# A change to a kernel

A Trainium2 kernel in raw Bass. Each change is traced through the code before it is run; then its result is given, and at the end why.

## The inputs

The reference program's inputs, by name, type and shape:

~~~text
L0_attn_u: float32 [2, 512, 256]
L0_attn_in_proj_kernel: float32 [256, 1288]
L0_attn_conv1d_weight: float32 [768, 4]
L0_attn_conv1d_bias: float32 [768]
L0_attn_dt_bias: float32 [8]
L0_attn_A_log: float32 [8]
L0_attn_D: float32 [8]
L0_attn_norm_weight: float32 [512]
L0_attn_out_proj_kernel: float32 [512, 256]
L0_ffn_in_gamma: float32 [256]
L0_ffn_in_beta: float32 [256]
L0_ffn_agg_w: float32 [256, 256]
L0_ffn_agg_b: float32 [256]
L0_ffn_pn_gamma: float32 [256]
L0_ffn_pn_beta: float32 [256]
L0_ffn_d1_w: float32 [256, 1024]
L0_ffn_d1_b: float32 [1024]
L0_ffn_d2_w: float32 [1024, 256]
L0_ffn_d2_b: float32 [256]
L0_ffn_bc_w: float32 [256, 256]
L0_ffn_bc_b: float32 [256]
L0_ffn_gate_w: float32 [256, 256]
L0_ffn_gate_b: float32 [256]
L0_ffn_out_gamma: float32 [256]
L0_ffn_out_beta: float32 [256]
~~~

## The kernel

This version passes the check below. Parts that the changes do not touch are left out, as marked.

~~~python
from contextlib import ExitStack
import concourse.bass as bass
from concourse import mybir
F32 = mybir.dt.float32
BF16 = mybir.dt.bfloat16
F32R = mybir.dt.float32r
AX = mybir.AxisListType
ALU = mybir.AluOpType
ACT = mybir.ActivationFunctionType
P = 128
def macaron_program(nc: bass.Bass, a, out):
    NB, L, D = a["u"].shape
    KT = D // P
    NT = NB * L // P
    NC = L // P
    DI, CW = a["out_proj"].shape[0], a["conv_w"].shape[1]
    NH = a["D"].shape[0]
# ... lines 18 to 21 left out
    H = a["d1_w"].shape[1]
    HT = H // P
    STEPS = 4
    PAIRS = NT // 2
    LAST = [NC * (b + 1) - 1 for b in range(NB)]
    ORDER = [3, 0, 7, 1, 2, 4, 5, 6]
    EPS_LN, EPS_FFN = 1e-5, 1e-6
    with ExitStack() as ctx:
        def sb(name, shape, dt=F32):
            return ctx.enter_context(nc.sbuf_tensor(name, shape, dt))
        def sem(name):
            return ctx.enter_context(nc.semaphore(name))
# ... lines 34 to 37 left out
        bank = [x[:, :] for x in banks]
        x_sb = [sb(f"x{n}", [P, NT, D]) for n in range(3)]
        x_sb.append(x_sb[0])
        xn = sb("xn", [P, NT, D])
        NI = a["in_proj"].shape[1]
        with ExitStack() as in_proj_only:
            xnT = in_proj_only.enter_context(nc.sbuf_tensor("xnT", [P, 2, KT, NT * P], F32R))
            w_in = in_proj_only.enter_context(nc.sbuf_tensor("w_in", [P, 2, KT, NI], F32R))
# ... lines 46 to 63 left out
        ones_r = sb("ones_r", [P, P], F32R)
        mhalf = sb("mhalf", [P, 1])
        w_out = sb("w_out", [P, XT, D])
        w_gate = sb("w_gate", [P, KT, D])
# ... lines 68 to 72 left out
        gate_b_parts = sb("gate_b_parts", [P, D], F32R)
        gam = sb("gam", [P, D])
        bet = sb("bet", [P, D])
# ... lines 76 to 86 left out
        def col(name):
            g, at, n = row_at[name]
            return cols[g][:, at:at + n]
# ... lines 90 to 100 left out
        LN_TILES = [g[1] for g in LN]
# ... lines 102 to 134 left out
        c1 = sb("c1", [P, HT])
        c1_half = sb("c1_half", [P, HT])
# ... lines 137 to 148 left out
        raw = [flat_xc[:, q * KT * H // 2:(q + 1) * KT * H // 2] for q in range(4)]
        xnT1 = flat_xc[:, 2 * KT * H:2 * KT * H + KT * NT * P].rearrange("p (t n) -> p t n", t=KT)
        AT_IN, AT_MEAN, AT_VAR, AT_DOWN, HW = 0, 8, 24, 32, 8
        def part(q, c):
            w = (w_d1, w_d2)[q // 2][:, c, :, :].rearrange("p t n -> p (t n)")
            n = KT * H // 2
            return w[:, q % 2 * n:(q % 2 + 1) * n]
# ... lines 156 to 176 left out
        raw_in = E_Sd[:, 0:KT * NI].rearrange("p (t n) -> p t n", t=KT)
# ... lines 178 to 181 left out
        after = sb("after", [P, P])
# ... lines 183 to 188 left out
        w_rest = [xt[:, 2 * q:2 * q + 2, :].rearrange("p t n -> p (t n)") for q in range(4)]
# ... lines 190 to 195 left out
        ld_xl, ld_agg, ld_gate, ld_bc, ld_aff, ld_head, ld_in, ld_conv, ld_out = map(
            sem, "ld_xl ld_agg ld_gate ld_bc ld_aff ld_head ld_in ld_conv ld_out".split())
        ld_rows = [sem(f"ld_rows{g}") for g in range(2)]
        ld_x = [sem(f"ld_x{b}") for b in range(NB)]
        ld_d = [sem(n) for n in ("ld_d1_first", "ld_d1_second", "ld_d2_first", "ld_d2_second")]
        consts_zeroed, consts_done, gamma_ready, beta_ready, out_scaled = map(
            sem, "consts_zeroed consts_done gamma_ready beta_ready out_scaled".split())
        rows_T, cols_ready = map(sem, "rows_T cols_ready".split())
        bn_done, ag_done, ve_done, rstd_done, nb_done, nb_in_done, xn_first, xn_mamba, xn2_done, xnn_done = map(
            sem, "bn_done ag_done ve_done rstd_done nb_done nb_in_done xn_first xn_mamba xn2_done xnn_done".split())
        last_ve_done, last_rstd_done = map(sem, "last_ve_done last_rstd_done".split())
# ... lines 207 to 213 stand in the diff
            sem, "last_ps agg_ps c0_done th0_done mean0_ps mu_done".split())
        th_done, sq_done, sq_left, sq_lo, t_left, t_lo, mean_ps, moments_done, m2_done, vs_done, rs_done, gWm_done, hc_done = map(
            sem, "th_done sq_done sq_left sq_lo t_left t_lo mean_ps moments_done m2_done vs_done rs_done gWm_done hc_done".split())
        c1_ps, gW_done, c1_done, h_ps, hs_done, hb_done, gelu_done, h_left, h_lo = map(
            sem, "c1_ps gW_done c1_done h_ps hs_done hb_done gelu_done h_left h_lo".split())
        d2_ps, rep_done, bc_ps, bc_b_done = map(sem, "d2_ps rep_done bc_ps bc_b_done".split())
        ob_done, o_done, og_done, xb_first, xb_done, x_done = map(sem, "ob_done o_done og_done xb_first xb_done x_done".split())
        dt_ps, dt_v, dt_n, dt_e, dt_l, dt_done, ea_done, dA_done, cs_ps, cs_done, rest_done, exps_done, wd_done = map(
            sem, "dt_ps dt_v dt_n dt_e dt_l dt_done ea_done dA_done cs_ps cs_done rest_done exps_done wd_done".split())
        proj_ps, tap0_done, conv_done, xc_done, z_ps, sz_done = map(
            sem, "proj_ps tap0_done conv_done xc_done z_ps sz_done".split())
        ones_r_done, gate_b_done, rows_zeroed = map(sem, "ones_r_done gate_b_done rows_zeroed".split())
        row_of, csT_ps, cs_hi_done, cs_rows_done, mov_done, stat_done = map(
            sem, "row_of csT_ps cs_hi_done cs_rows_done mov_done stat_done".split())
        seg_ready, E_done, M_done, G_ps, Bt_ps, Bt_done = map(
            sem, "seg_ready E_done M_done G_ps Bt_ps Bt_done".split())
# ... lines 230 to 268 left out
        def _(sp):
            def load_rows(g, names):
                for name in names:
                    _, at, n = row_at[name]
# ... lines 273 to 299 left out
        def _(pool):
# ... lines 301 to 312 left out
            def inv_root(dst, src, n):
                return pool.tensor_tensor(dst, src, mhalf[:, 0:1].to_broadcast([P, n]), ALU.pow)
            def ln_rstd(k):
                pool.wait_ge(ve_done, k + 1)
                n = slice(bn_before[k], bn_before[k + 1])
                inv_root(rstd[:, n], ve[:, n], len(LN_TILES[k])).then_inc(rstd_done, 1)
            def thought_rstd(n):
                pool.wait_ge(vs_done, n + 2)
                inv_root(rs[:, :], vs[:, :], NB).then_inc(rs_done, 1)
            def add_beta(x, part):
                pool.wait_ge(beta_ready, 1)
# ... lines 324 to 344 stand in the diff
                pool.tensor_tensor(seg_mov[:, g, :, :], cs_rows[:, g, :].unsqueeze(1).to_broadcast([P, NH, P]),
                                   head_of_row[:, :].unsqueeze(2).to_broadcast([P, NH, P]), ALU.mult).then_inc(mov_done, 1)
            def seg_stationary(g):
# ... lines 348 to 350 left out
                pool.tensor_tensor(seg_stat[:, QT * g:QT * (g + 1), :], cs_hi[:, g, :].bitcast(F32).unsqueeze(1).to_broadcast([P, QT, P]),
                                   tile_of_row[:, :].unsqueeze(2).to_broadcast([P, QT, P]), ALU.mult).then_inc(stat_done, 1)
            def per_head(dst, src, w):
                return pool.tensor_tensor(dst.rearrange("p (h q) -> p h q", h=NH), src.rearrange("p (h q) -> p h q", h=NH),
                                          w.unsqueeze(2).to_broadcast([P, NH, HD]), ALU.mult)
# ... lines 356 to 363 left out
            def scale_w_out():
                pool.wait_ge(ld_out, 16)
                pool.wait_ge(cols_ready, 2)
                for t in range(XT):
                    pool.tensor_scalar(w_out[:, t, :], w_out[:, t, :], col("norm_w")[:, t:t + 1], None, ALU.mult).then_inc(out_scaled, 1)
# ... lines 369 to 380 left out
            def tile_beta(p):
                pool.wait_ge(xn2_done, p + 1)
                add_beta(x_sb[2], slice(ORDER[p], ORDER[p] + 1))
            def add_xn2(p):
# ... lines 385 to 403 stand in the diff
            x_scaled(1)
            seg_stationary(0)
            seg_stationary(1)
# ... lines 407 to 461 left out
        def _(act):
            for name in ("pn_gamma", "pn_beta"):
                _, at, n = row_at[name]
# ... lines 465 to 467 left out
            def turn(r, g):
                n = PAIRS * r + g
                act.wait_ge(xnT_ps, n + 1)
                dst, done = (xnT1, xnT_done) if r == 0 else (xnT[:, 0, :, :], xnT_hi)
                act.activation(dst[:, :, 2 * P * g:2 * P * (g + 1)], bank[n % 2].rearrange("p (t n) -> p t n", t=KT),
                               ACT.Copy).then_inc(done, 1)
            def gate(i):
                act.wait_ge(gate_ps, i + 1)
                act.activation(sg[:, i, :], bank[(2, 3, 6, 7)[i % 4]][:, 0:D], ACT.Tanh, scale=0.5).then_inc(sg_done, 1)
# ... lines 477 to 491 left out
            def in_hi(t):
                act.wait_ge(ld_in, 16)
                act.activation(w_in[:, 0, t, :], raw_in[:, t, :], ACT.Copy).then_inc(w_in_hi, 1)
            def first_pair(g):
                at = bn_before[g]
                act.wait_ge(nb_in_done, g + 1)
                for n, i in enumerate(PAIR[g]):
                    act.activation(xn[:, i, :], x_sb[0][:, i, :], ACT.Identity, bias=nb_in[:, i:i + 1], scale=rstd[:, at + n:at + n + 1])\
                       .then_inc(xn_first, 1)
            def halve_affine():
                act.wait_ge(ld_aff, all_of(2))
                act.activation(gam[:, :], gam[:, :], ACT.Copy, scale=0.5).then_inc(gamma_ready, 1)
                act.activation(bet[:, :], bet[:, :], ACT.Copy, scale=0.5).then_inc(beta_ready, 1)
            act.wait_ge(consts_zeroed, 6)
            act.activation(warm[:, :], mhalf[:, :], ACT.Gelu).then_inc(warm_done, 1)
            act.activation(ones_r[:, :], ones[:, :], ACT.Copy).then_inc(ones_r_done, 1)
# ... lines 508 to 511 left out
            hi(2)
            hi(3)
            mid(2)
# ... lines 515 to 530 stand in the diff
                for n, i in enumerate(PAIR[g]):
                    act.wait_ge(nb_done, g + 1)
                    act.activation(xn[:, i, :], x_sb[1][:, i, :], ACT.Identity, bias=nb[:, i:i + 1], scale=rstd[:, at + n:at + n + 1])\
                       .then_inc(xn_mamba, 1)
            def tap0(n):
# ... lines 536 to 541 left out
                act.activation(cv[:, n % 3, :], bank[(2, 3, 4)[n % 3]], ACT.Identity,
                               bias=col("conv_b")[:, ct:ct + 1], scale=conv_w[:, ct, CW - 1:CW]).then_inc(tap0_done, 1)
# ... lines 544 to 581 left out
            def evac_xnT2(p):
# ... lines 583 to 586 left out
                act.activation(xnT2[:, p % 2, :, :], bank[1][:, 0:D].rearrange("p (t n) -> p t n", t=KT), ACT.Copy)\
                   .then_inc(xnT2_done, 1)
            def gate2(p):
                act.wait_ge(gate2_ps, p + 1)
                act.activation(sg[:, ORDER[p], :], bank[2 + p % 2][:, 0:D], ACT.Tanh, scale=0.5).then_inc(sg2_done, 1)
            def square(p):
                i = ORDER[p]
                act.wait_ge(u_done, p + 1)
                if p >= 1:
# ... lines 596 to 609 stand in the diff
            normalise_pair(1)
            turn(1, 0)
            turn(1, 1)
# ... lines 613 to 617 left out
            turn(1, 2)
# ... lines 619 to 622 left out
            turn(1, 3)
# ... lines 624 to 705 left out
        def _(pe):
# ... lines 707 to 709 left out
            def turn_rows(g):
                pe.wait_ge(ld_rows[g], all_of(len(ROWS[g])))
                pe.transpose(bank[g][:, 0:n_rows[g]], rows[g], ident[0:n_rows[g], 0:n_rows[g]]).then_inc(rows_T, 1)
            def after_last_reader(b, kind, n):
                uses = BANK_USES[b]
                at = uses.index((kind, n))
                if at > 0:
                    last, m = uses[at - 1]
                    pe.wait_ge(*{"turn": (xnT_lo, m + 1), "x": (xt_done, m + 1), "sums": (cs_rows_done, 1), "z": (sz_done, m + 1),
                                 "state": (S_done, m + 1), "G": (M_done, m + 1), "yoff": (yo_done, offs(m) + 1), "y": (yd_done, m + 1),
                                 "u": (uT_done, m + 1), "out": (x2_done, m + 1), "xn": (xnT2_done, m + 1)}[last])
            def turn(r, g):
                n = PAIRS * r + g
                if r == 1:
                    after_last_reader(g % 2, "turn", g)
                if 2 <= n < PAIRS + 2:
                    pe.wait_ge(xnT_done, n - 1)
                if r == 1:
                    pe.wait_ge(xn_mamba, 2 * g + 2)
                else:
                    pe.wait_ge(xn_first, 2 * g + 2)
                for i in PAIR[g]:
                    for t in range(KT):
# ... lines 733 to 740 stand in the diff
                elif i == 2:
# ... lines 742 to 753 stand in the diff
                pe.wait_ge(xl_done, 1)
                for t in range(KT):
                    last = average(AT_MEAN, t, xcol[:, t, :])
                last.then_inc(xl_ps, 1)
                turn_rows(0)
# ... lines 759 to 770 left out
            def thought_agg(f):
# ... lines 772 to 778 left out
                for m in range(KT):
                    at = m * (NB + 1)
                    for t in range(KT):
                        last = pe.matmul(bank[4][:, at:at + width], w_agg[:, t, m * P:(m + 1) * P], xg[:, t, 0:width],
                                         start=(t == 0), stop=(t == KT - 1))
                last.then_inc(agg_ps, 1)
            def first_mean(f):
                pe.wait_ge(th0_done, NB + f)
# ... lines 787 to 799 stand in the diff
                if n == 0:
                    pe.wait_ge(centre_done, 4)
                    pe.wait_ge(rows_zeroed, 3)
# ... lines 803 to 823 stand in the diff
                    for t in range(KT):
                        pe.matmul(both[:, m * 3 * NB:(m + 1) * 3 * NB], centre[:, 0 if t == m else 1, :], T_high[:, t, 0:3, :], start=False, stop=False)
            def down(f, s):
# ... lines 827 to 833 stand in the diff
                            last = pe.matmul(bank[5][:, AT_DOWN + m * 3 * NB:AT_DOWN + (m + 1) * 3 * NB], w_d2[:, c, t, m * P:(m + 1) * P],
                                             H_high[:, t, :, :], start=False, stop=(m == KT - 1 and c == 2 and t == HT - 1))
                last.then_inc(d2_ps, 1)
            def spread_bias(f):
                pe.wait_ge(ld_bc, all_of(2))
# ... lines 839 to 869 stand in the diff
                    dst = bank[5][:, i * 2 * NH:(i + 1) * 2 * NH]
                    for t in range(KT):
                        pe.matmul(dst, xnT[:, 0, t, tok], w_in[:, :, t, base:base + NH], start=(t == 0), stop=False)
                        last = pe.matmul(dst[:, 0:NH], xnT[:, 1, t, tok], w_in[:, 0, t, base:base + NH], start=False, stop=(t == KT - 1))
                    last.then_inc(dt_ps, 1)
            PARTS = ((0, 0), (0, 1), (1, 0))
            def project(n):
                b, ct = divmod(n, CT)
                if n < 2:
                    pe.wait_ge(sg_done, 5 + n)
                elif n == 2:
# ... lines 881 to 887 stand in the diff
                        last = pe.matmul(bank[(2, 3, 4)[n % 3]], w_in[:, w, t, DI + ct * P:DI + (ct + 1) * P], xnT[:, x, t, b * L:(b + 1) * L],
                                         start=(t == 0 and w + x == 0), stop=(t == KT - 1 and w == 1))
                last.then_inc(proj_ps, 1)
            def gate_z(n):
# ... lines 892 to 898 stand in the diff
                    for x, w in PARTS:
                        last = pe.matmul(bank[6 + n % 2], xnT[:, x, t, i * P:(i + 1) * P], w_in[:, w, t, 0:DI],
# ... lines 901 to 989 left out
            def gate2(p):
# ... lines 991 to 995 left out
                dst = bank[2 + p % 2][:, 0:D]
                for t in range(KT):
# ... lines 998 to 1012 stand in the diff
            turn(1, 1)
            dt_products((2 * 0, 2 * 0 + 1))
# ... lines 1015 to 1019 left out
            turn(1, 2)
# ... lines 1021 to 1023 left out
            turn(1, 3)
# ... lines 1025 to 1145 left out
        def _(dve):
            def ln_stats(k, src, wait):
                tiles = LN_TILES[k]
                at = bn_before[k]
                for n, i in enumerate(tiles):
                    wait(i)
                    dve.bn_stats(bn[:, at + n, :], src(n, i)).then_inc(bn_done, 1)
                for n, i in enumerate(tiles):
                    dve.wait_ge(bn_done, at + n + 1)
                    dve.bn_aggr(mv[:, at + n, :], bn[:, at + n, :]).then_inc(ag_done, 1)
                dve.wait_ge(ag_done, bn_before[k + 1])
                dve.tensor_scalar(ve[:, at:bn_before[k + 1]], mv[:, at:bn_before[k + 1], 1], LN_EPS[k], None, ALU.add).then_inc(ve_done, 1)
            def normalise(k, n, src, dst):
                at = bn_before[k] + n
                return dve.tensor_scalar(dst, src, mv[:, at, 0:1], rstd[:, at:at + 1], ALU.subtract, ALU.mult)
            wide = lambda v: v.unsqueeze(2).to_broadcast([P, v.shape[1], NB])
            def without_high(q, at, to):
                dve.wait_ge(w_hi, q + 1)
                if q < KT:
                    dve.scalar_tensor_tensor(out=w_rest[q][:, at:to], in0=raw[q][:, at:to], scalar=col("pn_gamma")[:, q:q + 1],
# ... lines 1166 to 1174 stand in the diff
                dve.wait_ge(cols_ready, g + 1)
            over_t = lambda v: v.unsqueeze(1).to_broadcast([P, KT, NB])
            agg_out = bank[4][:, 0:KT * (NB + 1)].rearrange("p (t c) -> p t c", t=KT)
            def centring():
                dve.wait_ge(consts_done, 3)
                dve.tensor_copy(ident_b[:, :], ident[:, :]).then_inc(centre_done, 1)
                dve.tensor_tensor(centre[:, 0, :], ident[:, :], avg[:, :], ALU.subtract).then_inc(centre_done, 1)
                dve.tensor_scalar(centre[:, 1, :], avg[:, :], -1.0, None, ALU.mult).then_inc(centre_done, 1)
                dve.tensor_copy(centre[:, 2, :], avg[:, :]).then_inc(centre_done, 1)
            def last_columns():
# ... lines 1185 to 1188 left out
                dve.tensor_tensor(xc_col[:, :, :], xcol[:, :, :], over_t(bank[5][:, AT_MEAN:AT_MEAN + NB]), ALU.subtract).then_inc(xl_done, 1)
# ... lines 1190 to 1192 left out
                dve.tensor_tensor(xg[:, :, 0:NB], xc_col[:, :, :], wide(col("in_gamma")), ALU.mult).then_inc(xg_done, 1)
                dve.tensor_copy(xg[:, :, NB:NB + 1], col("in_beta").unsqueeze(2)).then_inc(beta_in_done, 1)
                dve.wait_ge(xl_ps, 3)
                dve.tensor_scalar(vs[:, :], bank[5][:, AT_VAR:AT_VAR + NB], 1.0 + EPS_FFN, EPS_LN * EPS_FFN, ALU.mult, ALU.add).then_inc(vs_done, 1)
            def d2_bias():
                dve.tensor_copy(d2b[:, :, 0, :], wide(col("d2_b"))).then_inc(d2b_done, 1)
                dve.wait_ge(d2b_done, 1)
                dve.tensor_tensor(d2b[:, :, 1, :], d2b[:, :, 0, :], d2b_high[:, :, 0, :], ALU.subtract).then_inc(d2b_done, 1)
                dve.wait_ge(d2b_done, 2)
                dve.tensor_tensor(d2b[:, :, 2, :], d2b[:, :, 1, :], d2b_high[:, :, 1, :], ALU.subtract).then_inc(d2b_done, 1)
            def first_thought():
                dve.wait_ge(agg_ps, 1)
                dve.tensor_tensor(c0[:, :], agg_out[:, :, NB], col("agg_b"), ALU.add).then_inc(c0_done, 1)
                dve.wait_ge(c0_done, 1)
                dve.wait_ge(rs_done, 1)
# ... lines 1208 to 1218 stand in the diff
            def thought_centred(f):
                dve.wait_ge(mean0_ps, f + 1)
                mean = bank[5][:, AT_MEAN:AT_MEAN + NB]
                dve.tensor_tensor(T[:, :, 0, :], th[:, f, :, :], over_t(mean), ALU.subtract).then_inc(th_done, 1)
                dve.tensor_copy(mu[:, 0, :], mean).then_inc(mu_done, 1)
            def thoughts(f, s):
                return (STEPS + 1) * f + s + 1
            def step_parts(f, s):
                n = STEPS * f + s
                now = T[:, :, 0, :]
                dve.wait_ge(th_done, thoughts(f, s))
                dve.tensor_tensor(T[:, :, 1, :], now, T_high[:, :, 0, :], ALU.subtract).then_inc(t_left, 1)
                dve.tensor_tensor(T[:, :, 4, :], now, now, ALU.mult).then_inc(sq_done, 1)
                dve.wait_ge(t_left, n + 1)
                dve.tensor_tensor(T[:, :, 2, :], T[:, :, 1, :], T_high[:, :, 1, :], ALU.subtract).then_inc(t_lo, 1)
# ... lines 1234 to 1237 left out
            def step_mean(f, s):
# ... lines 1239 to 1247 left out
                dve.scalar_tensor_tensor(out=vs[:, :], in0=moments[:, 1, :], scalar=EPS_FFN, in1=m2[:, :], op0=ALU.add,
                                         op1=ALU.subtract).then_inc(vs_done, 1)
            def step_shift(n):
                dve.wait_ge(moments_done, n + 1)
                dve.wait_ge(gW_done, 1)
                dve.tensor_tensor(gWm[:, :, :], gW[:, :].unsqueeze(2).to_broadcast([P, HT, NB]),
                                  moments[:, 0, :].unsqueeze(1).to_broadcast([P, HT, NB]), ALU.mult).then_inc(gWm_done, 1)
            def step_sum(n):
                dve.wait_ge(h_ps, n + 1)
                hidden = bank[4][:, 0:HT * HW].rearrange("p (m r) -> p m r", m=HT)[:, :, 0:3 * NB]
                dve.tensor_reduce(hs[:, :, :], hidden.rearrange("p m (c j) -> p m j c", c=3), AX.X, ALU.add).then_inc(hs_done, 1)
                if n == 0:
                    dve.tensor_copy(gW[:, :], bank[4][:, 0:HT * HW].rearrange("p (m r) -> p m r", m=HT)[:, :, 3 * NB]).then_inc(gW_done, 1)
                    step_shift(0)
            def step_hidden(n):
# ... lines 1263 to 1268 stand in the diff
                for b in range(NB):
                    dve.scalar_tensor_tensor(out=hb[:, :, b], in0=hc[:, :, b], scalar=rs[:, b:b + 1], in1=c1[:, :], op0=ALU.mult,
                                             op1=ALU.add).then_inc(hb_done, 1)
            def step_gelu(n):
                dve.wait_ge(gelu_done, n + 1)
                dve.tensor_tensor(Hh[:, :, 1, :], Hh[:, :, 0, :], H_high[:, :, 0, :], ALU.subtract).then_inc(h_left, 1)
                dve.wait_ge(h_left, n + 1)
                dve.tensor_tensor(Hh[:, :, 2, :], Hh[:, :, 1, :], H_high[:, :, 1, :], ALU.subtract).then_inc(h_lo, 1)
            def step_end(f, s):
                n = STEPS * f + s
# ... lines 1279 to 1281 left out
            def repeat_thought(f):
                dve.wait_ge(th_done, thoughts(f, STEPS))
                dve.wait_ge(mu_done, thoughts(f, STEPS))
                mean = mu[:, STEPS % 2, :]
                for b in range(NB):
                    dve.tensor_scalar(th_rep[:, :, b, :], T[:, :, 0, b].unsqueeze(2).to_broadcast([P, KT, P]), mean[:, b:b + 1], 0.5,
                                      ALU.add, ALU.mult).then_inc(rep_done, 1)
            def gated(i):
                b = i // NC
                dve.scalar_tensor_tensor(out=o[:, i, :], in0=sg[:, i, :], scalar=1.0, in1=bank[4][:, b * D:(b + 1) * D],
                                         op0=ALU.add, op1=ALU.mult).then_inc(ob_done, 1)
            def out_centred(k):
                dve.wait_ge(gamma_ready, 1)
                for n, i in enumerate(LN_TILES[k]):
                    dve.scalar_tensor_tensor(out=o[:, i, :], in0=o[:, i, :], scalar=mv[:, bn_before[k] + n, 0:1], in1=gam[:, :],
                                             op0=ALU.subtract, op1=ALU.mult).then_inc(og_done, 1)
            def out_added(before, k):
# ... lines 1299 to 1305 stand in the diff
            def centred_2(p):
                i, at = ORDER[p], bn_before[OUT2[p // 2]] + p % 2
                dve.scalar_tensor_tensor(out=o[:, i, :], in0=o[:, i, :], scalar=mv[:, at, 0:1], in1=gam[:, :],
                                         op0=ALU.subtract, op1=ALU.mult).then_inc(og_done, 1)
            def added_2(p):
                i, at = ORDER[p], bn_before[OUT2[p // 2]] + p % 2
# ... lines 1312 to 1314 left out
                dve.scalar_tensor_tensor(out=x_sb[3][:, i, :], in0=o[:, i, :], scalar=rstd[:, at:at + 1],
                                         in1=x_sb[2][:, i, :], op0=ALU.mult, op1=ALU.add).then_inc(x_done, 1)
            tiles_of = lambda t: lambda n, i: t[:, i, :]
            x = x_sb[0]
            def first_bn(i):
                dve.wait_ge(ld_x[i // NC], 16)
                dve.bn_stats(bn[:, i, :], x[:, i, :]).then_inc(bn_done, 1)
            def first_ve(g):
                for i in PAIR[g]:
                    dve.wait_ge(bn_done, i + 1)
                    dve.bn_aggr(mv[:, i, :], bn[:, i, :]).then_inc(ag_done, 1)
                dve.wait_ge(ag_done, 2 * g + 2)
                dve.tensor_scalar(ve[:, 2 * g:2 * g + 2], mv[:, 2 * g:2 * g + 2, 1], EPS_LN, None, ALU.add).then_inc(ve_done, 1)
            def first_bias(g):
# ... lines 1329 to 1341 stand in the diff
                dve.wait_ge(rows_zeroed, 1)
                dve.tensor_scalar(gate_b_parts[0:2, :], rows_gate_b, -1.0, None, ALU.mult).then_inc(gate_b_done, 1)
                dve.wait_ge(gate_b_done, 1)
                dve.scalar_tensor_tensor(out=gate_b_parts[0:2, :], in0=gate_b_parts[0:2, :].bitcast(F32), scalar=after[0:2, 0:1],
                                         in1=rows_gate_b, op0=ALU.mult, op1=ALU.add).then_inc(gate_b_done, 1)
            def broadcast_bias():
                dve.wait_ge(ld_bc, all_of(2))
                dve.wait_ge(rows_zeroed, 2)
                dve.tensor_scalar(bc_b_low, rows_bc_b, 0.5, None, ALU.mult).then_inc(bc_b_done, 1)
                dve.tensor_scalar(bc_b_parts[0:2, :], rows_bc_b, -0.5, None, ALU.mult).then_inc(bc_b_done, 1)
                dve.wait_ge(bc_b_done, 2)
                dve.scalar_tensor_tensor(out=bc_b_parts[0:2, :], in0=bc_b_parts[0:2, :].bitcast(F32), scalar=after[0:2, 0:1],
                                         in1=bc_b_low, op0=ALU.mult, op1=ALU.add).then_inc(bc_b_done, 1)
# ... lines 1355 to 1359 left out
            def row_signs():
# ... lines 1361 to 1363 left out
                dve.tensor_tensor(quarter[:, 4:6], quarter[:, 0:2], quarter[:, 2:4], ALU.subtract).then_inc(row_of, 1)
                dve.wait_ge(row_of, 7)
                dve.tensor_tensor(q_hi, quarter[:, 4:5], q_all, ALU.subtract).then_inc(row_of, 1)
            centring()
# ... lines 1368 to 1429 stand in the diff
                dve.wait_ge(bc_ps, 1)
                dve.wait_ge(sg_done, i + 1)
                gated(i)
            def out_stats(g):
                ln_stats(OUT1[g], tiles_of(o), lambda i: dve.wait_ge(o_done, g + 1))
            def mamba_stats(g):
                ln_stats(MAMBA[g], tiles_of(x_sb[1]), lambda i: dve.wait_ge(x_done, i + 1))
            def mamba_bias(g):
                at = bn_before[MAMBA[g]]
                dve.wait_ge(rstd_done, MAMBA[g] + 1)
                dve.scalar_tensor_tensor(out=nb[:, 2 * g:2 * g + 2], in0=mv[:, at:at + 2, 0], scalar=-1.0, in1=rstd[:, at:at + 2],
                                         op0=ALU.mult, op1=ALU.mult).then_inc(nb_done, 1)
            def second_part(g):
                cols_g = slice(2 * P * g, 2 * P * (g + 1))
# ... lines 1444 to 1465 left out
            def convolve(n):
                b, ct = divmod(n, CT)
                dve.wait_ge(tap0_done, n + 1)
                for k in range(1, CW):
                    dst = cv[:, n % 3, k:L]
# ... lines 1471 to 1547 left out
            def last_xn(p):
                i, at = ORDER[p], bn_before[IN2[p]]
# ... lines 1550 to 1588 left out
            def last_scaled():
                dve.wait_ge(last_ps, 1)
                dve.tensor_tensor(xg[:, :, 0:NB], bank[5][:, AT_IN:AT_IN + KT * NB].rearrange("p (t b) -> p t b", t=KT), wide(col("in_gamma")),
                                  ALU.mult).then_inc(xg_done, 1)
# ... lines 1593 to 1606 stand in the diff
            out_centred(OUT1[0])
            out_stats(1)
            out_added(2 * 0, OUT1[0])
# ... lines 1610 to 1618 left out
            gated_1(7)
            out_stats(2)
# ... lines 1621 to 1629 stand in the diff
            out_centred(OUT1[3])
            mamba_bias(2)
            out_added(2 * 3, OUT1[3])
# ... lines 1633 to 1823 left out
~~~

## The check

Each version is built for the chip and then run in the instruction-level simulator with its race detector on. The run must end, and the outputs must be finite and agree with the reference within bounds. A version can fail by a data race, a semaphore race, a deadlock, NaN or inf, wrong values, a read of memory that it has not written, or a refusal by the build. The simulator fills memory that was never written with NaN and refuses most reads of bytes that still belong to an earlier tile.

## Change 1, to the kernel above

~~~diff
--- before.py
+++ after.py
@@ -207,7 +207,7 @@
         xnT_ps, xnT_done, gate_ps, sg_done = map(sem, "xnT_ps xnT_done gate_ps sg_done".split())
         w_in_hi, w_in_lo, xnT_hi, xnT_lo = map(sem, "w_in_hi w_in_lo xnT_hi xnT_lo".split())
         xnT2_ps, xnT2_done, gate2_ps, sg2_done = map(sem, "xnT2_ps xnT2_done gate2_ps sg2_done".split())
-        w_hi, w_left, w_mid, w_lo = map(sem, "w_hi w_left w_mid w_lo".split())
+        w_hi, w_left, w_mid, w_lo, w_lo_pool = map(sem, "w_hi w_left w_mid w_lo w_lo_pool".split())
         centre_done, d2b_done, warm_done = map(sem, "centre_done d2b_done warm_done".split())
         xl_ps, xl_done, beta_in_done, xg_done = map(sem, "xl_ps xl_done beta_in_done xg_done".split())
         last_ps, agg_ps, c0_done, th0_done, mean0_ps, mu_done = map(
@@ -324,21 +324,40 @@
                 pool.tensor_tensor(x[:, part, :], x[:, part, :],
                                    bet[:, :].unsqueeze(1).to_broadcast([P, part.stop - part.start, D]), ALU.add).then_inc(xb_done, 1)
             pool.wait_ge(consts_done, 3)
-            pool.wait_ge(vs_done, 1)
+            def low(q):
+                pool.wait_ge(w_mid, q + 1)
+                pool.wait_ge(w_left, 2 * (q + 1))
+                pool.tensor_tensor(part(q, 2), w_rest[q], part(q, 1), ALU.subtract).then_inc(w_lo_pool, 1)
+            def low_in(t, h):
+                pool.wait_ge(w_in_hi, t + 1)
+                half = slice(h * NI // 2, (h + 1) * NI // 2)
+                pool.tensor_tensor(w_in[:, 1, t, half], raw_in[:, t, half], w_in[:, 0, t, half].bitcast(F32), ALU.subtract).then_inc(w_in_lo, 1)
             pool.wait_ge(vs_done, 1)
             inv_root(rs[:, :], vs[:, :], NB).then_inc(rs_done, 1)
+            low(1)
+            low(2)
             thought_rstd(0)
+            ln_rstd(0)
             thought_rstd(1)
-            ln_rstd(0)
+            low_in(0, 0)
             ln_rstd(1)
+            low_in(0, 1)
             thought_rstd(2)
+            low_in(1, 0)
             ln_rstd(2)
+            low_in(1, 1)
             thought_rstd(3)
             ln_rstd(3)
             def add_xn(g):
                 pair = slice(2 * g, 2 * g + 2)
                 pool.wait_ge(ob_done, 2 * g + 2)
                 pool.tensor_tensor(o[:, pair, :], o[:, pair, :], xn[:, pair, :], ALU.add).then_inc(o_done, 1)
+            def pair_beta(g):
+                pair = slice(2 * g, 2 * g + 2)
+                pool.wait_ge(beta_ready, 1)
+                pool.wait_ge(xn_first, 2 * g + 2)
+                pool.tensor_tensor(x_sb[0][:, pair, :], x_sb[0][:, pair, :], bet[:, :].unsqueeze(1).to_broadcast([P, 2, D]), ALU.add)\
+                    .then_inc(xb_first, 1)
             def seg_moving(g):
                 pool.wait_ge(row_of, 8)
                 pool.wait_ge(cs_rows_done, 5)
@@ -385,19 +404,23 @@
                 i = ORDER[p]
                 pool.wait_ge(ob_done, NT + p + 1)
                 pool.tensor_tensor(o[:, i, :], o[:, i, :], xn[:, i, :], ALU.add).then_inc(o_done, 1)
-            scale_w_out()
+            pair_beta(0)
+            pair_beta(1)
             add_xn(0)
             add_xn(1)
             ln_rstd(OUT1[0])
             ln_rstd(OUT1[1])
+            pair_beta(2)
             ln_rstd(MAMBA[0])
             ln_rstd(MAMBA[1])
             add_xn(2)
             add_xn(3)
+            pair_beta(3)
             ln_rstd(OUT1[2])
             ln_rstd(OUT1[3])
             ln_rstd(MAMBA[2])
             ln_rstd(MAMBA[3])
+            scale_w_out()
             seg_moving(0)
             seg_moving(1)
             x_scaled(0)
@@ -515,16 +538,18 @@
             mid(3)
             gelu(0)
             in_hi(0)
+            in_hi(1)
+            first_pair(0)
             gelu(1)
-            first_pair(0)
-            in_hi(1)
+            turn(0, 0)
+            halve_affine()
             first_pair(1)
             gelu(2)
-            turn(0, 0)
-            halve_affine()
+            turn(0, 1)
             first_pair(2)
             gelu(3)
-            turn(0, 1)
+            gate(0)
+            turn(0, 2)
             def normalise_pair(g):
                 at = bn_before[MAMBA[g]]
                 act.wait_ge(o_done, g + 1)
@@ -596,14 +621,12 @@
                     act.wait_ge(ss_done, p)
                 act.activation(usq, yd[:, p % 2, :], ACT.Square, accum_out=ss[:, i:i + 1]).then_inc(ss_done, 1)
             first_pair(3)
-            turn(0, 2)
-            gate(0)
             gate(1)
+            turn(0, 3)
             gate(2)
             gate(3)
             gate(4)
             gate(5)
-            turn(0, 3)
             gate(6)
             gate(7)
             normalise_pair(0)
@@ -733,8 +756,8 @@
                         last = pe.transpose(bank[n % 2][:, t * 2 * P + (i % 2) * P:t * 2 * P + (i % 2 + 1) * P],
                                             xn[:, i, t * P:(t + 1) * P], ident[:, :])
                 last.then_inc(xnT_ps, 1)
-            def gate(i):
-                if i == 0:
+            def gate(i, parts=(0, 1, 2)):
+                if i == 0 and 0 in parts:
                     pe.wait_ge(ld_gate, all_of(2))
                 if i >= 4:
                     pe.wait_ge(sg_done, i - 3)
@@ -742,12 +765,14 @@
                     pe.wait_ge(c1_done, 2)
                 pe.wait_ge(xnT_done, i // 2 + 1)
                 dst = bank[(2, 3, 6, 7)[i % 4]][:, 0:D]
-                for t in range(KT):
-                    pe.matmul(dst, xnT1[:, t, i * P:(i + 1) * P], w_gate[:, t, :], start=(t == 0), stop=False)
-                if i == 0:
-                    pe.wait_ge(ones_r_done, 1)
-                    pe.wait_ge(gate_b_done, 2)
-                pe.matmul(dst, ones_r[:, :], gate_b_parts[:, :], start=False, stop=True).then_inc(gate_ps, 1)
+                for t in parts:
+                    if t < KT:
+                        pe.matmul(dst, xnT1[:, t, i * P:(i + 1) * P], w_gate[:, t, :], start=(t == 0), stop=False)
+                if KT in parts:
+                    if i == 0:
+                        pe.wait_ge(ones_r_done, 1)
+                        pe.wait_ge(gate_b_done, 2)
+                    pe.matmul(dst, ones_r[:, :], gate_b_parts[:, :], start=False, stop=True).then_inc(gate_ps, 1)
             def average(at, t, moving):
                 return pe.matmul(bank[5][:, at:at + NB], avg[:, :], moving, start=(t == 0), stop=(t == KT - 1))
             def last_in():
@@ -787,13 +812,14 @@
                 for t in range(KT):
                     last = average(AT_MEAN, t, th[:, f, t, :])
                 last.then_inc(mean0_ps, 1)
-            def bias_of_hidden(t):
+            def bias_of_hidden(t, tiles):
                 pe.wait_ge(ld_d[t], 16)
                 pe.wait_ge(cols_ready, 1)
-                for m in range(HT):
+                for m in tiles:
                     last = pe.matmul(bank[6][:, t * HT + m:t * HT + m + 1], raw[t][:, m * P:(m + 1) * P], col("pn_beta")[:, t:t + 1],
                                      start=True, stop=True)
-                last.then_inc(c1_ps, 1)
+                if HT - 1 in tiles:
+                    last.then_inc(c1_ps, 1)
             def means(f, s):
                 n = STEPS * f + s
                 pe.wait_ge(sq_lo, n + 1)
@@ -803,21 +829,27 @@
                 for t in range(KT):
                     last = pe.matmul(bank[5][:, AT_MEAN:AT_MEAN + 7 * NB], centre[:, 2, :], T_high[:, t, :, :], start=(t == 0), stop=(t == KT - 1))
                 last.then_inc(mean_ps, 1)
-            def up(f, s):
+            def up(f, s, tiles=range(HT)):
                 n = STEPS * f + s
-                if n == 0:
-                    pe.wait_ge(w_lo, 2 * KT)
-                    pe.wait_ge(d2b_done, 3)
-                    pe.wait_ge(c0_done, 1)
+                if 0 in tiles:
+                    pe.wait_ge(t_lo, n + 1)
+                    if n == 0:
+                        pe.wait_ge(w_lo, 2)
+                        pe.wait_ge(w_lo_pool, 1)
+                        pe.wait_ge(c0_done, 1)
+                        pe.wait_ge(rows_zeroed, 3)
                 width = 4 if n == 0 else 3
-                for m in range(HT):
+                for m in tiles:
                     for c in range(3):
                         for t in range(KT):
                             last = pe.matmul(bank[4][:, m * HW:m * HW + width * NB], w_d1[:, c, t, m * P:(m + 1) * P], T_high[:, t, 0:width, :],
                                              start=(c == 0 and t == 0), stop=(c == 2 and t == KT - 1))
-                last.then_inc(h_ps, 1)
+                if HT - 1 in tiles:
+                    last.then_inc(h_ps, 1)
             def carried(f, s):
                 pe.wait_ge(moments_done, STEPS * f + s + 1)
+                if f == 0 and s == 0:
+                    pe.wait_ge(d2b_done, 3)
                 both = bank[5][:, AT_DOWN:AT_DOWN + KT * 3 * NB]
                 pe.matmul(both, ident_b[:, :], d2b_high[:, :, :, :], start=True, stop=False)
                 for m in range(KT):
@@ -827,7 +859,8 @@
                 n = STEPS * f + s
                 pe.wait_ge(h_lo, n + 1)
                 if n == 0:
-                    pe.wait_ge(w_lo, 8)
+                    pe.wait_ge(w_lo, 4)
+                    pe.wait_ge(w_lo_pool, 2)
                 for m in range(KT):
                     for c in range(3):
                         for t in range(HT):
@@ -839,31 +872,50 @@
                 pe.wait_ge(bc_b_done, 3)
                 pe.matmul(bank[4], ones_r[:, :], bc_b_parts[:, :].unsqueeze(1).to_broadcast([P, NB, D]), start=True, stop=False)
             def spread(f):
-                pe.wait_ge(rep_done, NB * (f + 1))
                 for b in range(NB):
+                    pe.wait_ge(rep_done, NB * f + b + 1)
                     for t in range(KT):
                         last = pe.matmul(bank[4][:, b * D:(b + 1) * D], th_rep[:, t, b, :], w_bc[:, t, :], start=False,
                                          stop=(b == NB - 1 and t == KT - 1))
                 last.then_inc(bc_ps, 1)
             last_in()
-            bias_of_hidden(0)
+            bias_of_hidden(0, range(0, 2))
+            turn_rows(1)
+            bias_of_hidden(0, range(2, 5))
             thought_agg(0)
-            turn_rows(1)
+            bias_of_hidden(0, range(5, HT))
             first_mean(0)
-            for s in range(STEPS):
-                means(0, s)
-                up(0, s)
-                carried(0, s)
-                if s == 0:
-                    bias_of_hidden(1)
-                if s == 2:
-                    turn(0, 0)
-                if s == 3:
-                    turn(0, 1)
-                down(0, s)
+            bias_of_hidden(1, range(0, 3))
+            up(0, 0, range(0, 2))
+            means(0, 0)
+            up(0, 0, range(2, HT))
+            bias_of_hidden(1, range(3, HT))
+            carried(0, 0)
+            down(0, 0)
+            up(0, 1, range(0, 2))
+            means(0, 1)
+            up(0, 1, range(2, HT))
+            carried(0, 1)
+            turn(0, 0)
+            down(0, 1)
+            gate(0, (0,))
+            up(0, 2, range(0, 2))
+            means(0, 2)
+            up(0, 2, range(2, HT))
+            carried(0, 2)
+            turn(0, 1)
+            down(0, 2)
+            gate(0, (1,))
+            up(0, 3, range(0, 2))
+            means(0, 3)
+            up(0, 3, range(2, HT))
+            carried(0, 3)
+            turn(0, 2)
+            gate(0, (2,))
+            down(0, 3)
             def dt_products(tiles):
                 base = DI + CD
-                pe.wait_ge(w_in_lo, KT)
+                pe.wait_ge(w_in_lo, 2 * KT)
                 for i in tiles:
                     pe.wait_ge(xnT_lo, i // 2 + 1)
                     tok = slice(i * P, (i + 1) * P)
@@ -881,7 +933,7 @@
                     pe.wait_ge(ob_done, NT)
                 else:
                     pe.wait_ge(conv_done, (CW - 1) * (n - 2))
-                pe.wait_ge(w_in_lo, KT)
+                pe.wait_ge(w_in_lo, 2 * KT)
                 pe.wait_ge(xnT_lo, (b + 1) * NC // 2)
                 for t in range(KT):
                     for w, x in PARTS:
@@ -892,7 +944,7 @@
                 after_last_reader(6 + n % 2, "z", n)
                 if n < 2:
                     pe.wait_ge(sg_done, 7 + n)
-                pe.wait_ge(w_in_lo, KT)
+                pe.wait_ge(w_in_lo, 2 * KT)
                 i = Z_ORDER[n]
                 pe.wait_ge(xnT_lo, i // 2 + 1)
                 for t in range(KT):
@@ -998,15 +1050,14 @@
                     pe.matmul(dst, xnT2[:, p % 2, t, :], w_gate[:, t, :], start=(t == 0), stop=False)
                 pe.matmul(dst, ones_r[:, :], gate_b_parts[:, :], start=False, stop=True).then_inc(gate2_ps, 1)
             spread_bias(0)
-            turn(0, 2)
+            gate(1, (0,))
             spread(0)
-            gate(0)
-            gate(1)
+            gate(1, (1, 2))
             gate(2)
             gate(3)
             gate(4)
+            turn(0, 3)
             gate(5)
-            turn(0, 3)
             gate(6)
             gate(7)
             turn(1, 0)
@@ -1166,9 +1217,9 @@
                                              in1=part(q, 0)[:, at:to], op0=ALU.mult, op1=ALU.subtract).then_inc(w_left, (to - at) // 512)
                 else:
                     dve.tensor_tensor(w_rest[q][:, at:to], raw[q][:, at:to], part(q, 0)[:, at:to], ALU.subtract).then_inc(w_left, (to - at) // 512)
-            def low(q, at, to):
+            def low(q):
                 dve.wait_ge(w_mid, q + 1)
-                dve.tensor_tensor(part(q, 2)[:, at:to], w_rest[q][:, at:to], part(q, 1)[:, at:to], ALU.subtract).then_inc(w_lo, (to - at) // 512)
+                dve.tensor_tensor(part(q, 2), w_rest[q], part(q, 1), ALU.subtract).then_inc(w_lo, 2)
             def columns(g):
                 dve.wait_ge(rows_T, g + 1)
                 dve.tensor_copy(cols[g][:, :], bank[g][:, 0:n_rows[g]]).then_inc(cols_ready, 1)
@@ -1208,11 +1259,13 @@
                 for b in range(NB):
                     dve.scalar_tensor_tensor(out=th[:, 0, :, b], in0=agg_out[:, :, b], scalar=rs[:, b:b + 1], in1=c0[:, :], op0=ALU.mult,
                                              op1=ALU.add).then_inc(th0_done, 1)
-            def hidden_bias():
-                dve.wait_ge(c1_ps, 2)
-                dve.tensor_tensor(c1_half[:, :], bank[6][:, 0:HT], col("d1_b"), ALU.add).then_inc(c1_done, 1)
-                dve.wait_ge(c1_done, 1)
-                dve.tensor_tensor(c1[:, :], bank[6][:, HT:2 * HT], c1_half[:, :], ALU.add).then_inc(c1_done, 1)
+            def hidden_bias(t):
+                dve.wait_ge(c1_ps, t + 1)
+                if t == 0:
+                    dve.tensor_tensor(c1_half[:, :], bank[6][:, 0:HT], col("d1_b"), ALU.add).then_inc(c1_done, 1)
+                else:
+                    dve.wait_ge(c1_done, 1)
+                    dve.tensor_tensor(c1[:, :], bank[6][:, HT:2 * HT], c1_half[:, :], ALU.add).then_inc(c1_done, 1)
             def second_thought():
                 dve.wait_ge(agg_ps, 2)
                 dve.tensor_tensor(th[:, 1, :, :], agg_out[:, :, 0:NB], wide(c0[:, :]), ALU.add).then_inc(th0_done, 1)
@@ -1263,6 +1316,8 @@
                 dve.wait_ge(hs_done, n + 1)
                 dve.wait_ge(gWm_done, n + 1)
                 dve.tensor_tensor(hc[:, :, :], hs[:, :, :], gWm[:, :, :], ALU.subtract).then_inc(hc_done, 1)
+                if n == 0:
+                    hidden_bias(1)
                 dve.wait_ge(hc_done, n + 1)
                 dve.wait_ge(rs_done, n + 2)
                 dve.wait_ge(c1_done, 2)
@@ -1299,7 +1354,7 @@
                 dve.wait_ge(rstd_done, k + 1)
                 for n, i in enumerate(LN_TILES[k]):
                     dve.wait_ge(og_done, before + n + 1)
-                    dve.wait_ge(xb_first, i + 1)
+                    dve.wait_ge(xb_first, i // 2 + 1)
                     at = bn_before[k] + n
                     dve.scalar_tensor_tensor(out=x_sb[1][:, i, :], in0=o[:, i, :], scalar=rstd[:, at:at + 1],
                                              in1=x_sb[0][:, i, :], op0=ALU.mult, op1=ALU.add).then_inc(x_done, 1)
@@ -1329,13 +1384,6 @@
                 dve.wait_ge(rstd_done, g + 1)
                 dve.scalar_tensor_tensor(out=nb_in[:, 2 * g:2 * g + 2], in0=mv[:, 2 * g:2 * g + 2, 0], scalar=-1.0, in1=rstd[:, 2 * g:2 * g + 2],
                                          op0=ALU.mult, op1=ALU.mult).then_inc(nb_in_done, 1)
-            def low_in(t):
-                dve.wait_ge(w_in_hi, t + 1)
-                dve.tensor_tensor(w_in[:, 1, t, :], raw_in[:, t, :], w_in[:, 0, t, :].bitcast(F32), ALU.subtract).then_inc(w_in_lo, 1)
-            def tile_beta(i):
-                dve.wait_ge(beta_ready, 1)
-                dve.wait_ge(xn_first, i + 1)
-                dve.tensor_tensor(x[:, i, :], x[:, i, :], bet[:, :], ALU.add).then_inc(xb_first, 1)
             def gate_bias():
                 dve.wait_ge(ld_gate, all_of(2))
                 dve.wait_ge(consts_done, 3)
@@ -1368,62 +1416,58 @@
             last_columns()
             without_high(0, 0, 1024)
             without_high(1, 0, 1024)
-            low(0, 0, 1024)
-            first_thought()
-            low(1, 0, 1024)
             columns(1)
             d2_bias()
+            low(0)
+            first_thought()
+            without_high(2, 0, 1024)
+            hidden_bias(0)
             thought_centred(0)
             step_parts(0, 0)
-            without_high(2, 0, 1024)
+            without_high(3, 0, 1024)
             step_mean(0, 0)
-            without_high(3, 0, 1024)
-            low(2, 0, 1024)
-            low(3, 0, 512)
-            hidden_bias()
+            low(3)
             step_sum(0)
             step_hidden(0)
-            low(3, 512, 1024)
             step_gelu(0)
             first_bn(0)
             first_bn(1)
+            first_ve(0)
             step_end(0, 0)
             step_parts(0, 1)
+            first_bias(0)
             step_mean(0, 1)
-            first_ve(0)
             step_shift(1)
+            first_bn(2)
+            first_bn(3)
             step_sum(1)
             step_hidden(1)
-            first_bias(0)
-            first_bn(2)
             step_gelu(1)
-            first_bn(3)
             first_ve(1)
-            gate_bias()
+            first_bn(4)
+            first_bn(5)
             step_end(0, 1)
             step_parts(0, 2)
             first_bias(1)
             step_mean(0, 2)
-            first_bn(4)
             step_shift(2)
+            gate_bias()
             step_sum(2)
             step_hidden(2)
-            first_bn(5)
             step_gelu(2)
             first_ve(2)
-            broadcast_bias()
+            first_bn(6)
+            first_bn(7)
             step_end(0, 2)
             step_parts(0, 3)
             first_bias(2)
             step_mean(0, 3)
-            first_bn(6)
             step_shift(3)
+            first_ve(3)
             step_sum(3)
             step_hidden(3)
-            first_bn(7)
             step_gelu(3)
-            first_ve(3)
-            tile_beta(0)
+            broadcast_bias()
             first_bias(3)
             step_end(0, 3)
             def gated_1(i):
@@ -1593,14 +1637,8 @@
             repeat_thought(0)
             row_constants()
             row_signs()
-            tile_beta(1)
-            tile_beta(2)
-            low_in(0)
-            tile_beta(3)
             gated_1(0)
-            low_in(1)
             gated_1(1)
-            tile_beta(4)
             gated_1(2)
             gated_1(3)
             out_stats(0)
@@ -1621,9 +1659,6 @@
             out_centred(OUT1[2])
             second_part(0)
             second_part(1)
-            tile_beta(5)
-            tile_beta(6)
-            tile_beta(7)
             out_added(2 * 2, OUT1[2])
             out_stats(3)
             mamba_stats(2)
~~~

### Trace

1. Hunks, in order.
   - New semaphore `w_lo_pool`.
   - Pool gains `low(1)`, `low(2)`, half-width `low_in` and `pair_beta`. One duplicate `vs_done` wait goes, and `scale_w_out` moves later.
   - ACT reorders `in_hi`, `first_pair`, `turn` and `gate`.
   - PE splits `gate` into parts, and splits `bias_of_hidden` (bank 6) and `up` (bank 4) by tile ranges. The `w_lo`, `d2b_done`, `w_in_lo` and `rep_done` waits change, and PE gets a new order.
   - DVE `low` covers a whole q. `hidden_bias` is split by t, with the first half early. `out_added` waits `i // 2 + 1`. `low_in` and `tile_beta` leave DVE, and the step order changes.

2. Low parts of the weights. DVE runs `low(0)` and `low(3)`, each adding 2 to `w_lo`; Pool adds 1 to `w_lo_pool` for q=1 and again for q=2. `up` at n=0 needs q=0 and q=1: `w_lo` at 2 can only be `low(0)`, and `w_lo_pool` at 1 only `low(1)`. `down` needs 4 and 2, which is all of them. Pool's read of `w_rest[q]` is covered by `pool.wait_ge(w_left, 2 * (q + 1))`, since `without_high` runs 0,1,2,3 at 2 each, and `part(q, 1)` by `w_mid`.

3. Could Pool block on `low(2)`? It needs `w_left` 6, which comes after `first_thought`, and that needs `rs_done` 1. Pool issues that `inv_root` before `low(1)`, so no cycle forms.

4. `low_in`: four increments, all on Pool, and the three printed waits ask for `2 * KT` = 4 (`KT` is 2: `PARTS` and `low_in(1, 1)` fit it). `raw_in` is readable after `w_in_hi`, which follows `ld_in` on ACT. SBUF operands only, so Pool may touch them.

5. `pair_beta(g)` rewrites `x_sb[0]` tiles 2g and 2g+1. ACT's read of them ends at `xn_first` 2g+2, which is waited. DVE's `bn_stats` reads precede `ve_done`, which Pool waited for in `ln_rstd(0..3)`. `out_added` for i=0,1 needs 1, for i=4 needs 3, for i=7 needs 4; pairs are done in order, so the counts identify them.

6. Deadlock over the steps? Trip s=1: PE `turn(0, 0)` needs `xn_first` 2, hence `nb_in_done` 1 (DVE `first_bias(0)`), hence `rstd_done` 1 (Pool, after `thought_rstd(0)`), hence `ve_done` 1 from `first_ve(0)` before `step_end(0, 0)`. ACT runs `first_pair(0)` before `gelu(1)`, and `first_bias(0)` precedes `step_mean(0, 1)` on DVE. Every arrow points backwards.

7. Trip s=3: `turn(0, 2)` needs `xnT_done` 1 and `xn_first` 6, and ACT's `first_pair(2)` precedes `gelu(3)`. `gate(0, (2,))` needs `gate_b_done` 2, made by `gate_bias` before `step_sum(2)`. Afterwards `turn(0, 3)` comes after `gate(4)`, which needs `sg_done` 1 and `xnT_done` 3; ACT has `gate(0)` and `turn(0, 2)` before it waits for `xnT_ps` 4. `gate(6)` needs `xnT_done` 4, and ACT's `turn(0, 3)` comes before its `gate(2)`. No cycle.

8. Split `gate(0)`: its group stays open in bank 2 while other matmuls go to banks 0, 1, 4 and 5. Starting flags elsewhere clear only their own bank, so the partial sum survives. `gate(1, (0,))` in bank 3 is likewise alone.

9. Split `up`: tiles 0 and 1 now run before `means`. They wait `t_lo` n+1, plus `rows_zeroed` 3 and `c0_done` at n=0. Bank 4's previous DVE reads (`agg_out`, then `step_sum`) lie ahead of that `t_lo` on DVE. `h_ps` fires only with tile HT-1. `carried` now waits `d2b_done` 3 at its first trip.

10. `spread` waits `rep_done` b+1 per b at f=0, and `repeat_thought` fills `th_rep` in b order. `turn_rows(1)` into bank 1 needs only `ld_rows[1]`, and `columns(1)` follows on DVE before `first_thought`, so it is read well before `turn(0, 1)` rewrites bank 1.

11. Bank 6. `bias_of_hidden(0, ...)` fills columns 0..HT-1 and fires `c1_ps` 1. PE then runs `first_mean(0)`, which waits `th0_done` 2, and `bias_of_hidden(1, range(0, 3))`, which writes `bank[6]` columns HT..HT+2. That call waits only `ld_d[1]` and `cols_ready` 1.

12. On DVE, after `first_thought` come `without_high(2, 0, 1024)` and `hidden_bias(0)`. The latter waits `dve.wait_ge(c1_ps, t + 1)`, that is 1, and reads `bank[6][:, 0:HT]`. The old version waited for `c1_ps` 2, so all bank-6 writes were over before any read.

13. Does anything order the DVE read against those three matmuls? From PE to DVE: `c1_ps` 1 and `agg_ps` precede them, and the next signal after them, `mean_ps` or `c1_ps` 2, is waited for later than `hidden_bias(0)`. `mean0_ps` is both earlier on PE and waited for later on DVE. From DVE to PE: `th0_done` 2 is raised before the read, and `c1_done` is waited for only at `gate(2)`. The intervening `w_hi` 3 is an ACT signal with no printed tie to these matmuls. No edge closes it.

14. The columns are disjoint, so is it harmless? The Trainium skill's PSUM page says a TensorE write and a VectorE access in one bank and quadrant at once collide even at disjoint columns, and the hardware does not arbitrate. The kernel itself respects this: `carried` reads neither moments nor anything made from them, yet waits `moments_done` before writing `AT_DOWN` in bank 5.

15. The rest of that call, `bias_of_hidden(1, range(3, HT))`, follows `up(0, 0, ...)`, which waited `t_lo` 1. That signal comes after `hidden_bias(0)` on DVE, so this half is ordered. `hidden_bias(1)` waits `c1_ps` 2, which PE fires without needing `hc_done`.

16. Weighing. Counts, deadlock and values hold in the printed lines. What remains is the pair on bank 6: PE's first three matmuls of t=1 against DVE's `c1_half` read, with no semaphore between. In time PE would probably finish during `without_high(2)`, so the values would likely be right; a detector that looks only at overlapping bytes or actual overlap would stay silent. A detector that checks ordering per bank would report it. The forecast is a PSUM bank conflict on bank 6.

Verdict before the run: it fails with a data race (chance of passing: 30 in 100).

### Result

The version failed with a data race.

~~~text
PsumBankConflict: PSUM bank conflict (core 0): PE WRITE(bank6) and the earlier DVE READ(bank6) both use PSUM bank 6, partitions 0-31, and nothing orders them: the earlier instruction is DVE instruction #23 and engine PE is only synchronized with DVE instructions through #21.
Prior Instruction I-2478 : DVE TensorTensor wait:S[c1_ps]>=1 out=[dt.float32@c1_half_set:[[8, 128], [1, 8]]] in=[dt.float32@bank6_set:[[512, 128], [1, 8]], dt.float32@cols1_set+2:[[20, 128], [1, 8]]] op=AluOpType.add  update:S[c1_done]++1
Current Instruction I-745 :  PE Matmult wait:S[cols_ready]>=1 out=[dt.float32@bank6_set+8:[[512, 128], [1, 1]]] in=[dt.float32@cols0_set+9:[[10, 128], [1, 1]], dt.float32@xc_set+1024:[[6144, 128], [1, 128]]] start_tensor_calc=True stop_tensor_calc=True tile_size=(128, 128) tile_position=(0, 0) 
~~~

## Trying a fix

Step 13 found this: PE's first `bias_of_hidden(1, range(0, 3))` matmul (I-745, waiting only `cols_ready`) against DVE's `c1_half` read (I-2478, #23, bank 6), with DVE known through #21. A repair must make PE wait for `c1_done` 1 before that call.

~~~diff
--- before.py
+++ after.py
@@ -886,4 +886,5 @@
             bias_of_hidden(0, range(5, HT))
             first_mean(0)
+            pe.wait_ge(c1_done, 1)
             bias_of_hidden(1, range(0, 3))
             up(0, 0, range(0, 2))
~~~

`c1_done` 1 is raised by the read itself, so all later bank 6 writes follow it. The second increment follows `c1_ps` 2, hence this wait. No new deadlock is expected: the next call, `up(0, 0, range(0, 2))`, already waits `t_lo` 1, which DVE raises after `hidden_bias(0)`, and the delayed matmuls raise no signal. The remaining risk is a second fault hidden by the first, for instance in aliased buffers whose lines are left out. Chance of passing: 84 in 100.

The patched version passed the check.

The run confirms that the wait closes the reported fault and that no hidden fault stops the check; the version was not run on a chip. The patch cures it; the three matmuls now start only after DVE's `c1_half` read is done. The cause's "waiting only `cols_ready`" omits `ld_d[1]`. Its "must" is too strong: the call could instead stand after `up(0, 0, range(0, 2))`, which waits for `t_lo` 1, though no run tested that.

## Why change 1 failed

The deciding rule is that the bank counts, not the columns. The Trainium skill's PSUM page says a TensorE write and a VectorE access overlapping in one bank and quadrant raise an error, with wrong reads, even at disjoint columns. A chip would be harmed whenever the two overlap in time, which nothing prevents (not run). In the starting kernel `dve.wait_ge(c1_ps, 2)` preceded both reads, so the writes of both halves were over.

The trace in hindsight. The forecast was right, and by the true cause: steps 11 to 13 name the pair, and step 13 decides by finding no edge either way. The patched version supplies the edge from DVE to PE and passes.

Step 16's "PE would probably finish during `without_high(2)`" was a timing guess and is not borne out: the message calls the DVE read the earlier access.

Step 13's "`c1_done` is waited for only at `gate(2)`" agrees with the printed lines: the kernel listing shows `elif i == 2:` directly above that wait.

The result settles step 16's doubt: the check judges ordering per bank, not overlapping bytes.

To carry over. When a wait that covered several PSUM reads is split so that one read goes earlier, list every TensorE write to that bank in the quadrants that the read touches, other columns included, and find what orders each against the read, before it or after it.
